# A change to a kernel

A Trainium2 kernel in raw Bass. Each change is traced through the code before it is run; then its result is given, and at the end why.

## The inputs

From the reference program:

~~~python
kernel_name = 'mk_xattn_seq_d1_seqx_r4_9a088f'
~~~

The reference program's inputs, by name, type and shape:

~~~text
x: float32 [2, 1024, 256]
ctx_768: float32 [2, 64, 192]
L0_xattn_ln1_g: float32 [256]
L0_xattn_ln1_b: float32 [256]
L0_xattn_ln2_g: float32 [256]
L0_xattn_ln2_b: float32 [256]
L0_xattn_ln3_g: float32 [256]
L0_xattn_ln3_b: float32 [256]
L0_xattn_sa_wq: float32 [256, 1024]
L0_xattn_sa_wk: float32 [256, 1024]
L0_xattn_sa_wv: float32 [256, 1024]
L0_xattn_sa_wo: float32 [1024, 256]
L0_xattn_sa_bo: float32 [256]
L0_xattn_ca_wq: float32 [256, 1024]
L0_xattn_ca_wk: float32 [192, 1024]
L0_xattn_ca_wv: float32 [192, 1024]
L0_xattn_ca_wo: float32 [1024, 256]
L0_xattn_ca_bo: float32 [256]
L0_xattn_ff_w1: float32 [256, 2048]
L0_xattn_ff_b1: float32 [2048]
L0_xattn_ff_w2: float32 [1024, 256]
L0_xattn_ff_b2: float32 [256]
~~~

## The kernel

This version passes the check below. Parts that the changes do not touch are left out, as marked.

~~~python
from contextlib import ExitStack
import concourse.bass as bass
from concourse import mybir
F32 = mybir.dt.float32
F32R = mybir.dt.float32r
ALU = mybir.AluOpType
ACT = mybir.ActivationFunctionType
AX = mybir.AxisListType.X
ds = bass.ds
P = 128
BANK = 512
EPS = 1e-5
def build_block(nc, x, cond, ln1_g, ln1_b, ln2_g, ln2_b, ln3_g, ln3_b, sa_wq, sa_wk, sa_wv, sa_wo, sa_bo,
                ca_wq, ca_wk, ca_wv, ca_wo, ca_bo, ff_w1, ff_b1, ff_w2, ff_b2, out):
    B, S, D = x.shape
    T, DC = cond.shape[1:]
    DA = sa_wq.shape[1]
    FF = ff_w2.shape[0]
    DH = 64
    NH = DA // DH
    NP = NH // 2
    NT = S // P
    KD = D // P
    NF = FF // P
    UP = 4
    NU = NP * UP
    UT = 4
    NPT = 4
    SCALE = float(DH) ** -0.5
    assert (B, S, D, T, DC, DA, FF) == (2, 1024, 256, 64, 192, 1024, 1024)
    with ExitStack() as ctx:
        def sb(name, shape, dt=F32):
            return ctx.enter_context(nc.sbuf_tensor(name, shape, dt))
        def sem(name):
            return ctx.enter_context(nc.semaphore(name))
        X = sb("X", [P, NT, D])
        hT = [sb("hT_hi", [P, KD, S], F32R), sb("hT_lo", [P, KD, S], F32R)]
        PR = sb("PR", [P, 2, UT, S])
        PT = [sb("PT_hi", [P, NPT, BANK], F32R), sb("PT_lo", [P, NPT, BANK], F32R)]
        QKT = sb("QKT", [P, 4, S], F32R)
        QKS = sb("QKS", [P, 6, S], F32R)
        VS = [sb(f"VS{h}", [P, NT, P], F32R) for h in range(2)]
        VX = sb("VX", [P, NT, P], F32R)
        WV_hi = sb("WV_hi", [P, KD, DA], F32R)
        OT = [sb("OT_hi", [P, BANK], F32R), sb("OT_lo", [P, BANK], F32R)]
# ... lines 46 to 51 left out
        ident = sb("ident", [P, P])
# ... lines 53 to 68 left out
        M_d = nc.dram_tensor("scratch_m", [2, B, P, KD, DA], F32, kind="Internal").ap()
        VW_d = nc.dram_tensor("scratch_vw", [2, B, P, NP, D], F32, kind="Internal").ap()
        V_d = nc.dram_tensor("scratch_v", [NH, P, NT, P], F32, kind="Internal").ap()
        SC = [ctx.enter_context(nc.psum_tensor(f"SC{i}", [P, 2 * BANK], F32)) for i in range(2)]
        TP = [ctx.enter_context(nc.psum_tensor(f"TP{i}", [P, BANK], F32)) for i in range(2)]
        PV = ctx.enter_context(nc.psum_tensor("PV", [P, BANK], F32))
        MISC = ctx.enter_context(nc.psum_tensor("MISC", [P, BANK], F32))
# ... lines 76 to 83 left out
        E = [PR[:, 1, i, :] for i in range(4)]
        G = [PR[:, 0, i, 0:BANK] for i in range(2)]
        U32 = [PR[:, 0, 2 + i, 0:BANK] for i in range(2)]
        WV = [WV_hi, QKS[:, 4:6, :]]
        vstage = [VS[0][:, :, :], VS[1][:, :, :], VX[:, :, :], QKS[:, 3, :].rearrange("p (k c) -> p k c", c=P)]
        NV = 2 * NT
# ... lines 90 to 92 left out
        m_x = sem("m_x"); m_out = sem("m_out"); m_cst = sem("m_cst"); m_cnd = sem("m_cnd")
        m_kv = sem("m_kv"); m_caq = sem("m_caq"); m_cao = sem("m_cao"); m_scr = [sem(f"m_scr{i}") for i in range(4)]
        m_w = sem("m_w"); m_wo = [sem("m_wo0"), sem("m_wo1")]; m_f = [sem("m_f0"), sem("m_f1")]
        m_qk = [sem("m_qk0"), sem("m_qk1")]; m_v = [sem("m_v0"), sem("m_v1")]
        m_m = sem("m_m"); m_vw = sem("m_vw")
        waited = sem("waited")
        p_id = sem("p_id"); p_blk = sem("p_blk")
        p_w = sem("p_w"); p_wo = [sem("p_wo0"), sem("p_wo1")]; p_f = sem("p_f"); p_wh = sem("p_wh")
# ... lines 101 to 104 left out
        s_sc = sem("s_sc"); d_max = sem("d_max"); a_exp = sem("a_exp"); d_rd = sem("d_rd")
        s_pt = sem("s_pt"); a_ph = sem("a_ph"); d_pl = sem("d_pl"); s_pv = sem("s_pv")
# ... lines 107 to 114 left out
        TERMS = [(0, 0), (0, 1), (1, 0)]
        PROJ = [("q", 0), ("k", 0), ("k", 1), ("q", 1)]
        NQ = len(PROJ)
        CHUNKS = 16
        def wait_apart(eng, signal, value):
            eng.wait_ge(signal, value)
            eng.sem_inc(waited, 1)
        block = ctx.enter_context(nc.Block())
        @block.sync
        def _(sp):
            def move(to, of, signal):
                sp.dma_start(to.bitcast(F32), of.bitcast(F32)).then_inc(signal, 16)
            def load_w(p):
                for m, w in enumerate((sa_wq, sa_wk)):
                    sp.dma_start(w_raw[:, m, :, :], w.rearrange("(k p) n -> p k n", p=P)[:, :, ds(p * P, P)])\
                      .then_inc(m_w, 16)
            def load_wo(h, p):
                for half in range(2):
                    sp.dma_start(wo_raw[h][64 * half:64 * half + 64, :], sa_wo[ds(p * P + 64 * h, 64), :])\
                      .then_inc(m_wo[h], 16)
            def place_qk(h):
                r = slice(64 * h, 64 * h + 64)
                for slot, (top, bottom) in enumerate(((0, 1), (2, 2), (3, 3))):
                    move(QKS[0:64, 3 * h + slot, :], QKT[r, top, :], m_qk[h])
                    move(QKS[64:128, 3 * h + slot, :], QKT[r, bottom, :], m_qk[h])
            def load_v(h, p):
                move(VS[h][:, :, :], V_d[ds(2 * p + h, 1)].rearrange("a p k c -> p (a k) c"), m_v[h])
            cw = lambda w: (w[0:P, :], w[P:DC, :])
# ... lines 143 to 169 left out
            with sp.Fori(0, B) as b:
                sp.wait_ge(s_pre, 25)
                sp.dma_start(X[:, :, :], x[ds(b, 1), :, :].rearrange("a (t p) d -> p (a t) d", p=P)).then_inc(m_x, 16)
                def moves(p, first, last):
                    g, U0 = b * NP + p, b * NU + p * UP
                    if not last:
                        wait_apart(sp, p_w, g + 2)
                        load_w_next(p)
                    if not first:
                        wait_apart(sp, s_pv, NT * U0)
                        load_v(1, p)
                    wait_apart(sp, p_wo[1], g + 1)
                    load_wo_next(1, p)
                    wait_apart(sp, p_wo[0], g + 1)
                    load_wo_next(0, p)
                    if last:
                        return
                    wait_apart(sp, d_qkv, NQ * (g + 1) + 4)
                    wait_apart(sp, s_sc, UT * (U0 + 2))
                    place_qk(0)
                    wait_apart(sp, s_sc, UT * (U0 + 4))
                    place_qk(1)
                    wait_apart(sp, s_pv, NT * (U0 + 2))
                    load_v(0, p + 1)
                def load_w_next(p):
                    nxt = p + 2
                    load_w(nxt if isinstance(nxt, int) and nxt < NP else (nxt % NP if isinstance(nxt, int) else nxt))
                def load_wo_next(h, p):
                    nxt = p + 1
                    load_wo(h, nxt % NP if isinstance(nxt, int) else nxt)
                wait_apart(sp, d_qkv, NQ * (b * NP) + NQ)
                place_qk(0)
                for i in range(NV):
                    wait_apart(sp, d_v, b * NV + i + 1)
                    move(V_d[8 * (i % 2):8 * (i % 2) + 8, :, i // 2, :].rearrange("h p c -> p h c"), vstage[i % 4], m_vst[i % 4])
                for i in range(4):
                    wait_apart(sp, m_vst[i], 16 * (NV // 4) * (b + 1))
                load_v(0, 0)
                load_v(1, 0)
                place_qk(1)
                wait_apart(sp, p_w, b * NP + 1)
                load_w(1)
                moves(0, True, False)
# ... lines 213 to 216 left out
                for i in range(NPT):
                    sp.wait_ge(m_scr[i], 64 * (16 // NPT))
                for h in range(2):
                    wait_apart(sp, m_qk[h], 96 * (b + 1) * NP)
                for l in range(2):
                    move(Mx[l], M_d[l, ds(b, 1)].rearrange("a p k n -> p (a k) n"), m_m)
                wait_apart(sp, s_sc, UT * NU * (b + 1))
                for l in range(2):
                    move(VWx[l], VW_d[l, ds(b, 1)].rearrange("a p n d -> p (a n) d"), m_vw)
# ... lines 226 to 231 left out
        def _(pool):
            def split(raw, hi, lo, count):
                nc.gpsimd.tensor_copy(hi, raw).then_inc(p_wh, 1)
                pool.wait_ge(p_wh, count)
                return nc.gpsimd.tensor_tensor(lo, raw, hi.bitcast(F32), ALU.subtract)
            nc.gpsimd.memset(ident[:, :], 0.0).then_inc(p_id, 1)
            pool.wait_ge(p_id, 1)
            nc.gpsimd.affine_select(out=ident[:, :], in_=ident[:, :], compare_op=ALU.not_equal, fill=1.0,
# ... lines 240 to 244 left out
            def load_chunk(c):
                stage = f_raw[:, c % 2, :]
                if c < 4:
                    dma = pool.dma_start(stage, sa_wv[P * (c // 2):P * (c // 2 + 1), BANK * (c % 2):BANK * (c % 2 + 1)])
                elif c < 12:
                    k, n = (c - 4) // 4, (c - 4) % 4
                    dma = pool.dma_start(stage, ff_w1[P * k:P * (k + 1), BANK * n:BANK * (n + 1)])
                else:
                    dma = pool.dma_start(stage.rearrange("p (f d) -> p f d", d=D),
                                         ff_w2[2 * P * (c - 12):2 * P * (c - 11), :].rearrange("(f p) d -> p f d", p=P))
                dma.then_inc(m_f[c % 2], 16)
            def chunk(l, c):
                if c < 4:
                    return WV[l][:, c // 2, BANK * (c % 2):BANK * (c % 2 + 1)]
                if c < 12:
                    return W1[l][:, (c - 4) // 4, BANK * ((c - 4) % 4):BANK * ((c - 4) % 4 + 1)]
                return W2[l][:, 2 * (c - 12):2 * (c - 11), :].rearrange("p f d -> p (f d)")
# ... lines 262 to 271 left out
            with pool.Fori(0, B) as b:
                def add_bias(i):
                    pool.wait_ge(d_z, NT * (3 * b + i + 1))
                    if i == 0:
                        pool.wait_ge(m_cst, 16 * 10)
                    nc.gpsimd.tensor_tensor(X[:, :, :], X[:, :, :],
                                            bias_row[:, i:i + 1, :].to_broadcast([P, NT, D]), ALU.add).then_inc(p_xb, 1)
                def split_wo(h, p, count):
                    g = b * NP + p
                    pool.wait_ge(m_wo[h], 32 * (g + 1))
                    if not (isinstance(p, int) and p == 0):
                        wait_apart(pool, s_op, 2 * UP * g - 4 * (1 - h))
                    else:
                        wait_apart(pool, d_z, NT * (3 * b + 1))
                    split(wo_raw[h][:, :], wo_s[h][0][:, :], wo_s[h][1][:, :], count).then_inc(p_wo[h], 1)
                def split_w(p, count):
                    g = b * NP + p
                    pool.wait_ge(m_w, 32 * (g + 1))
                    wait_apart(pool, s_qkv, NQ * g)
                    split(w_raw[:, :, :, :], w_s[0][:, :, :, :], w_s[1][:, :, :, :], count).then_inc(p_w, 1)
                per_b = 3 * NP + 4
# ... lines 293 to 303 left out
                pool.wait_ge(m_w, 32 * ((b + 1) * NP + 1))
                wait_apart(pool, s_qkv, NQ * (b + 1) * NP)
                split(w_raw[:, :, :, :], w_s[0][:, :, :, :], w_s[1][:, :, :, :], base + 3 * NP).then_inc(p_w, 1)
                add_bias(1)
                for t in range(NT):
                    C = b * NT + t
# ... lines 310 to 321 left out
        def _(pe):
# ... lines 323 to 359 left out
            def transpose_h(L):
                for n in range(4):
                    r, k = n // 2, n % 2
                    pe.wait_ge(d_z, NT * L + 4 * r + 4)
                    for i in range(4):
                        last = nc.tensor.transpose(SC[r][:, k * BANK + i * P:k * BANK + (i + 1) * P],
                                                   z[:, 4 * r + i, k * P:(k + 1) * P], ident[:, :])
                    last.then_inc(s_tr, 1)
            with pe.Fori(0, B) as b:
                def project(n, bank):
                    kind, half = PROJ[n]
                    m = "qk".index(kind)
                    for c, (l, r) in enumerate(TERMS):
                        for k in range(KD):
                            last = mm(bank[:, :], w_s[l][:, m, k, :], hT[r][:, k, half * BANK:(half + 1) * BANK],
                                      start=(c == 0 and k == 0), stop=(c == 2 and k == KD - 1))
                    last.then_inc(s_qkv, 1)
                def scores(tau):
                    h, qt = tau // 8 % 2, tau % 8
                    for half in range(2):
                        for l in range(2):
                            last = mm(SC[tau % 2][:, half * BANK:(half + 1) * BANK], QKS[:, 3 * h, qt * P:(qt + 1) * P],
                                      QKS[:, 3 * h + 1 + l, half * BANK:(half + 1) * BANK], start=(l == 0), stop=(l == 1))
                    last.then_inc(s_sc, 1)
                def attend(U, s, j):
                    h = s // 2
                    pe.wait_ge(d_pl, NT * U + j + 1)
                    for l in range(2):
                        last = mm(PV[:, :], VS[h][:, j, :], PT[l][:, j % NPT, :], start=(j == 0 and l == 0),
                                  stop=(j == NT - 1 and l == 1))
                    last.then_inc(s_pv, 1)
                def project_out(U, h, k):
                    for i in (2 * k, 2 * k + 1):
                        for c, (l, r) in enumerate(TERMS):
                            last = mm(MISC[:, D * (i % 2):D * (i % 2) + D], OT[l][:, i * P:(i + 1) * P],
                                      wo_s[h][r][:, :], start=(c == 0), stop=(c == 2))
                    last.then_inc(s_op, 1)
# ... lines 397 to 409 left out
                                      start=(c == 0 and k == 0), stop=(c == 2 and k == KD - 1))
                    last.then_inc(s_v, 1)
                pe.wait_ge(d_v, NV * (b + 1))
                pe.wait_ge(m_qk[0], 96 * (b * NP + 1))
                for tau in range(5):
                    if tau >= 2:
                        pe.wait_ge(a_exp, UT * NU * b + tau - 1)
                    scores(tau)
                def pair(p, first, last):
                    g, U0 = b * NP + p, b * NU + p * UP
                    for s in range(UP):
                        U = U0 + s
                        for j in range(NT):
                            if j == 0:
                                pe.wait_ge(a_exp, UT * U + UT)
                            if not (first and s == 0 and j < 2):
                                pe.wait_ge(d_pl, NT * U + j - 1)
                            for i in range(UT):
                                tr = nc.tensor.transpose(TP[j % 2][:, i * P:(i + 1) * P],
                                                         PR[:, s % 2, i, j * P:(j + 1) * P], ident[:, :])
                            tr.then_inc(s_pt, 1)
                            if j < 3 and not (first and s == 0):
                                attend(U - 1, (s - 1) % UP, j + 5)
                            if j == 4:
                                if s == 0:
                                    pe.wait_ge(m_v[0], 16 * (g + 1))
                                if s == 2:
                                    pe.wait_ge(m_v[1], 16 * (g + 1))
                                if not (first and s == 0):
                                    pe.wait_ge(d_ol, U)
                                attend(U, s, 0)
                            if j >= 4:
                                attend(U, s, j - 3)
                            tau = UT * s + 5 + j // 2
                            if j % 2 == 0 and not (last and tau >= 16):
                                pe.wait_ge(a_exp, UT * U0 + tau - 1)
                                if tau == 8:
                                    pe.wait_ge(m_qk[1], 96 * (g + 1))
                                if tau == 16:
                                    pe.wait_ge(m_qk[0], 96 * (g + 2))
                                scores(tau)
                            if j in (1, 3) and s < 2 and not last:
                                n = 2 * s + j // 2
                                if n == 0:
                                    pe.wait_ge(p_w, g + 2)
                                if j == 3 or (first and s < 2):
                                    pe.wait_ge(d_qkv, NQ * (g + 1) + n)
                                else:
                                    pe.wait_ge(d_x, 2 * U - 2)
                                project(n, MISC)
                            if j in (5, 7) and not (first and s == 0):
                                if j == 5:
                                    pe.wait_ge(d_ol, U)
                                    if s % 2 == 1:
                                        pe.wait_ge(p_wo[s // 2], g + 1)
                                    if s < 2 and not last:
                                        pe.wait_ge(d_qkv, NQ * (g + 1) + 2 * s + 2)
                                    elif not (first and s == 1):
                                        pe.wait_ge(d_x, 2 * U - 2)
                                else:
                                    pe.wait_ge(d_x, 2 * U - 1)
                                project_out(U - 1, (s - 1) % UP // 2, (j - 5) // 2)
                pair(0, True, False)
                with pe.Fori(1, NP - 1) as p:
                    pair(p, False, False)
                pair(NP - 1, False, True)
                UE = (b + 1) * NU
                for j in range(5, 8):
                    attend(UE - 1, 3, j)
                pe.wait_ge(d_ol, UE)
                for k in range(2):
                    pe.wait_ge(d_x, 2 * UE - 2 + k)
                    project_out(UE - 1, 1, k)
                transpose_h(3 * b + 1)
                pe.wait_ge(d_hl, 4 * (3 * b + 1) + 4)
                pe.wait_ge(m_m, 32 * (b + 1))
                for t in range(NT + 3):
                    C = b * NT + t
# ... lines 488 to 521 left out
                def ff_down(F, r, f):
                    pe.wait_ge(d_ul, F + 1)
                    for i in range(4):
                        bank = ((TP[0], TP[1]), (PV, MISC))[r][i // 2]
                        for c, (l, m) in enumerate(TERMS):
                            last = mm(bank[:, D * (i % 2):D * (i % 2) + D], PT[l][:, f % NPT, i * P:(i + 1) * P],
                                      W2[m][:, f, :], start=(f == 0 and c == 0 and i % 2 == 0),
                                      stop=(f == NF - 1 and c == 2), skip_group_check=True)
                    last.then_inc(s_w2, 1)
                for r in range(2):
                    for f in range(NF + 2):
                        F = b * 2 * NF + r * NF + f
# ... lines 534 to 546 left out
        def _(act):
            for i in range(16):
                bank = SC[i // 2 % 2][:, BANK * (i % 2):BANK * (i % 2 + 1)]
                act.wait_ge(s_pre, 10 + i)
                if i >= NPT:
                    act.wait_ge(m_scr[i % NPT], 64 * (i // NPT))
                nc.scalar.copy(PT[0][:, i % NPT, :], bank).then_inc(a_pre, 1)
            for i in range(NPT):
                act.wait_ge(m_scr[i], 64 * (16 // NPT))
            with act.Fori(0, B) as b:
                def norm(L):
                    act.wait_ge(d_mv, NT * (L + 1))
                    nc.scalar.activation(sd[:, :], mv[:, :, 1], ACT.Sqrt, bias=EPS).then_inc(a_sd, 1)
                    for n in range(4):
                        r, k = n // 2, n % 2
                        act.wait_ge(d_h, 4 * L + n + 1)
                        nc.scalar.copy(hT[0][:, k, r * BANK:(r + 1) * BANK], h32[:, k, r * BANK:(r + 1) * BANK]).then_inc(a_hh, 1)
                def split_qkv(g, n, bank):
                    kind, half = PROJ[n]
                    act.wait_ge(s_qkv, NQ * g + n + 1)
                    nc.scalar.mul(QKT[:, 2 * "qk".index(kind), half * BANK:(half + 1) * BANK], bank[:, :],
                                  SCALE if kind == "q" else 1.0).then_inc(a_qkv, 1)
                def exp(U0, tau):
                    u = tau // UT
                    act.wait_ge(d_max, UT * U0 + tau + 1)
                    nc.scalar.activation(PR[:, u % 2, tau % UT, :], SC[tau % 2][:, :], ACT.Exp,
                                         bias=nmax[:, tau % 4:tau % 4 + 1],
                                         accum_out=den[:, u % 2, tau % UT:tau % UT + 1]).then_inc(a_exp, 1)
                def split_out(U, first):
                    act.wait_ge(s_pv, NT * U + NT)
                    if not first:
                        act.wait_ge(s_op, 2 * U)
                    nc.scalar.copy(OT[0][:, :], PV[:, :]).then_inc(a_oh, 1)
                norm(3 * b)
                for n in range(NQ):
                    split_qkv(b * NP, n, (MISC, PV, TP[0], TP[1])[n])
                for i in range(NV):
                    act.wait_ge(s_v, b * NV + i + 1)
                    if i >= 4:
                        act.wait_ge(m_vst[i % 4], 16 * (b * (NV // 4) + i // 4))
                    nc.scalar.copy(vstage[i % 4][:, :, 0:DH],
                                   SC[i % 4 // 2][:, BANK * (i % 2):BANK * (i % 2 + 1)].rearrange("p (h d) -> p h d", d=DH))\
# ... lines 589 to 591 left out
                def pair(p, first, last):
                    g, U0 = b * NP + p, b * NU + p * UP
                    for s in range(UP):
                        U = U0 + s
                        for j in range(NT):
                            act.wait_ge(s_pt, NT * U + j + 1)
                            if not (first and s == 0 and j < NPT):
                                act.wait_ge(s_pv, NT * U + j - NPT + 1)
                            nc.scalar.copy(PT[0][:, j % NPT, :], TP[j % 2][:, :]).then_inc(a_ph, 1)
                            tau = UT * s + 5 + j // 2
                            if j % 2 == 1 and not (last and tau >= 16):
                                if j == 7:
                                    act.wait_ge(d_rd, U + 1)
                                exp(U0, tau)
                            if j == 3 and not (first and s == 0):
                                split_out(U - 1, first and s == 1)
                            if j in (2, 4) and s < 2 and not last:
                                n = 2 * s + j // 2 - 1
                                if n == 0:
                                    act.wait_ge(m_qk[1], 96 * (g + 1))
                                    act.wait_ge(m_qk[0], 96 * (g + 1))
                                split_qkv(g + 1, n, MISC)
                pair(0, True, False)
                with act.Fori(1, NP - 1) as p:
                    pair(p, False, False)
# ... lines 617 to 619 left out
                for t in range(NT + 2):
                    C = b * NT + t
                    if t < NT:
                        act.wait_ge(d_cs, C + 1)
                        nc.scalar.activation(E[t % 4], E[t % 4], ACT.Exp).then_inc(a_ce, 1)
                    if t >= 2:
                        for k in range(2):
                            act.wait_ge(s_ct, 2 * (C - 2) + k + 1)
                            if t >= 4:
                                act.wait_ge(s_co, C - 3)
                            nc.scalar.copy(PT[0][:, (2 * (t - 2) + k) % NPT, :], TP[k][:, :]).then_inc(a_ch, 1)
                norm(3 * b + 2)
                for r in range(2):
                    for f in range(NF + 1):
                        F = b * 2 * NF + r * NF + f
                        if f < NF:
                            act.wait_ge(s_ff, F + 1)
                            if r or f >= 2:
                                act.wait_ge(d_u, F - 1)
                            nc.scalar.activation(G[f % 2], SC[f % 2][:, 0:BANK], ACT.Gelu,
                                                 bias=b1[:, NF + f:NF + f + 1]).then_inc(a_g, 1)
                        if f >= 1:
                            act.wait_ge(d_u, F)
                            if r or f - 1 >= NPT:
                                act.wait_ge(s_w2, F - NPT)
                            nc.scalar.copy(PT[0][:, (f - 1) % NPT, :], U32[(f - 1) % 2]).then_inc(a_uh, 1)
        @block.vector
        def _(dve):
            V = nc.vector
            sub = ALU.subtract
            dve.wait_ge(s_pre, 1)
            V.tensor_copy(cndT[:, 0, :], MISC[:, 0:P])
            V.tensor_copy(cndT[0:DC - P, 1, :], MISC[0:DC - P, P:2 * P]).then_inc(d_pre, 1)
            dve.wait_ge(p_blk, 2)
            for m, blk in enumerate((kblk, vblk)):
# ... lines 655 to 662 left out
            for i in range(4):
                dve.wait_ge(s_pre, 6 + i)
                V.tensor_copy(wqT[:, 2 * i:2 * i + 2, :].rearrange("p n c -> p (n c)"),
                              (TP[0], TP[1], PV, MISC)[i][:, :]).then_inc(d_pre, 1)
            for i in range(16):
                bank = SC[i // 2 % 2][:, BANK * (i % 2):BANK * (i % 2 + 1)]
                dve.wait_ge(a_pre, i + 1)
                V.tensor_tensor(PT[1][:, i % NPT, :], bank, PT[0][:, i % NPT, :].bitcast(F32), sub).then_inc(d_pre, 1)
            with dve.Fori(0, B) as b:
                def norm(L, i):
# ... lines 673 to 680 left out
                    for t in range(NT):
                        V.tensor_scalar(z[:, t, :], X[:, t, :], mv[:, t, 0:1], rs[:, t:t + 1], sub, ALU.mult).then_inc(d_z, 1)
                    for n in range(5):
                        r, k = n // 2, n % 2
# ... lines 685 to 688 left out
                        if n >= 1:
                            r, k = (n - 1) // 2, (n - 1) % 2
                            dve.wait_ge(a_hh, 4 * L + n)
                            V.tensor_tensor(hT[1][:, k, r * BANK:(r + 1) * BANK], h32[:, k, r * BANK:(r + 1) * BANK],
                                            hT[0][:, k, r * BANK:(r + 1) * BANK].bitcast(F32), sub).then_inc(d_hl, 1)
                def split_qkv(g, n, bank):
                    kind, half = PROJ[n]
                    dve.wait_ge(a_qkv, NQ * g + n + 1)
                    m, cols = 2 * "qk".index(kind), slice(half * BANK, (half + 1) * BANK)
                    V.scalar_tensor_tensor(QKT[:, m + 1, cols], bank[:, :], SCALE if kind == "q" else 1.0,
                                           QKT[:, m, cols].bitcast(F32), ALU.mult, sub).then_inc(d_qkv, 1)
                def rowmax(U0, tau, fresh):
                    dve.wait_ge(s_sc, UT * U0 + tau + 1)
                    if not fresh:
                        dve.wait_ge(a_exp, UT * U0 + tau - 3)
                    V.tensor_reduce(nmax[:, tau % 4:tau % 4 + 1], SC[tau % 2][:, :], AX, ALU.max, negate=True).then_inc(d_max, 1)
                def split_out(U):
                    dve.wait_ge(a_oh, U + 1)
                    V.tensor_tensor(OT[1][:, :], PV[:, :], OT[0][:, :].bitcast(F32), sub).then_inc(d_ol, 1)
                def add_out(U, s, k):
                    dve.wait_ge(s_op, 2 * U + k + 1)
                    for i in (2 * k, 2 * k + 1):
                        t = UT * (s % 2) + i
                        last = V.scalar_tensor_tensor(X[:, t, :], MISC[:, D * (i % 2):D * (i % 2) + D],
                                                      rden[:, s % 2, i:i + 1], X[:, t, :], ALU.mult, ALU.add)
                    last.then_inc(d_x, 1)
                dve.wait_ge(m_x, 16 * (b + 1))
                dve.wait_ge(m_cst, 160)
# ... lines 717 to 719 left out
                for i in range(NV):
                    dve.wait_ge(a_v, b * NV + i + 1)
                    V.tensor_tensor(vstage[i % 4][:, :, DH:P],
                                    SC[i % 4 // 2][:, BANK * (i % 2):BANK * (i % 2 + 1)].rearrange("p (h d) -> p h d", d=DH),
                                    vstage[i % 4][:, :, 0:DH].bitcast(F32), sub).then_inc(d_v, 1)
                for tau in range(5):
                    rowmax(b * NU, tau, tau < 4)
                dve.wait_ge(p_xb, 3 * b + 1)
                def pair(p, first, last):
                    g, U0 = b * NP + p, b * NU + p * UP
                    for s in range(UP):
                        U = U0 + s
                        for j in range(NT):
                            dve.wait_ge(a_ph, NT * U + j + 1)
                            V.tensor_tensor(PT[1][:, j % NPT, :], TP[j % 2][:, :], PT[0][:, j % NPT, :].bitcast(F32),
                                            sub).then_inc(d_pl, 1)
                            tau = UT * s + 5 + j // 2
                            if j % 2 == 0 and not (last and tau >= 16):
                                rowmax(U0, tau, False)
                            if j == 1:
                                dve.wait_ge(a_exp, UT * U + UT)
                                if not (first and s < 2):
                                    dve.wait_ge(d_x, 2 * U - 2)
                                V.reciprocal(rden[:, s % 2, :], den[:, s % 2, :]).then_inc(d_rd, 1)
                            if j == 0 and not (first and s < 2):
                                add_out(U - 2, (s - 2) % UP, 1)
                            if j == 3 and not (first and s == 0):
                                split_out(U - 1)
                            if j in (2, 4) and s < 2 and not last:
                                split_qkv(g + 1, 2 * s + j // 2 - 1, MISC)
                            if j == 6 and not (first and s == 0):
                                add_out(U - 1, (s - 1) % UP, 0)
                pair(0, True, False)
                with dve.Fori(1, NP - 1) as p:
                    pair(p, False, False)
                pair(NP - 1, False, True)
                add_out((b + 1) * NU - 2, 2, 1)
                split_out((b + 1) * NU - 1)
                for k in range(2):
                    add_out((b + 1) * NU - 1, 3, k)
                dve.wait_ge(d_x, 2 * NU * (b + 1))
                norm(3 * b + 1, 1)
                dve.wait_ge(p_xb, 3 * b + 2)
                for t in range(NT + 3):
                    C = b * NT + t
                    if t < NT:
                        ps3 = SC[t % 2][:, :].rearrange("p (h k) -> p h k", k=T)
                        bc = lambda v: v[:, t % 2, :].rearrange("p (h a) -> p h a", a=1).to_broadcast([P, NH, T])
                        dve.wait_ge(s_cs, C + 1)
                        V.tensor_reduce(cmax[:, t % 2, :], ps3, AX, ALU.max).then_inc(d_cm, 1)
                        dve.wait_ge(d_cm, C + 1)
                        if t >= 4:
                            dve.wait_ge(s_ct, 2 * (C - 3))
                        V.tensor_tensor(E[t % 4].rearrange("p (h k) -> p h k", k=T), ps3, bc(cmax), sub).then_inc(d_cs, 1)
                    if 1 <= t < NT + 1:
                        dve.wait_ge(a_ce, C)
# ... lines 776 to 781 left out
                    if 2 <= t < NT + 2:
                        for k in range(2):
                            dve.wait_ge(a_ch, 2 * (C - 2) + k + 1)
                            slot = (2 * (t - 2) + k) % NPT
                            V.tensor_tensor(PT[1][:, slot, :], TP[k][:, :], PT[0][:, slot, :].bitcast(F32), sub).then_inc(d_cl, 1)
                    if t >= 3:
                        dve.wait_ge(s_co, C - 2)
                        V.tensor_tensor(X[:, t - 3, :], (PV, MISC)[(t - 3) % 2][:, 0:D], X[:, t - 3, :], ALU.add).then_inc(d_cx, 1)
                dve.wait_ge(d_cx, NT * (b + 1))
                norm(3 * b + 2, 2)
                dve.wait_ge(p_xb, 3 * b + 3)
                for r in range(2):
                    for f in range(NF + 1):
                        F = b * 2 * NF + r * NF + f
# ... lines 796 to 801 left out
                        if f >= 1:
                            dve.wait_ge(a_uh, F)
                            V.tensor_tensor(PT[1][:, (f - 1) % NPT, :], U32[(f - 1) % 2],
                                            PT[0][:, (f - 1) % NPT, :].bitcast(F32), sub).then_inc(d_ul, 1)
                    dve.wait_ge(s_w2, NF * (2 * b + r + 1))
                    for i in range(2):
                        xs = X[:, 4 * r + 2 * i:4 * r + 2 * i + 2, :].rearrange("p t d -> p (t d)")
                        V.tensor_tensor(xs, ((TP[0], TP[1]), (PV, MISC))[r][i][:, :], xs, ALU.add).then_inc(d_fx, 1)
_INS = ['x', 'ctx_768'] + ['L0_xattn_' + n for n in (
    'ln1_g', 'ln1_b', 'ln2_g', 'ln2_b', 'ln3_g', 'ln3_b', 'sa_wq', 'sa_wk', 'sa_wv', 'sa_wo', 'sa_bo',
    'ca_wq', 'ca_wk', 'ca_wv', 'ca_wo', 'ca_bo', 'ff_w1', 'ff_b1', 'ff_w2', 'ff_b2')]
_OUTS = [((2, 1024, 256), 'float32')]
def kernel(**inputs):
# ... lines 815 to 820 left out
    for name in _INS:
        a = _np.ascontiguousarray(inputs[name])
        arrays[f"in_{name}_dram"] = a
        args.append(nc.dram_tensor(f"in_{name}_dram", a.shape, _mybir.dt.from_np(a.dtype), kind="ExternalInput").ap())
    for i, (shape, dtype) in enumerate(_OUTS):
        dt = _mybir.dt.from_np(_np.dtype(dtype))
        args.append(nc.dram_tensor(f"out_{i}_dram", shape, dt, kind="ExternalOutput").ap())
# ... lines 828 to 832 left out
~~~

## The check

Each version is built for the chip and then run in the instruction-level simulator with its race detector on. The run must end, and the outputs must be finite and agree with the reference within bounds. A version can fail by a data race, a semaphore race, a deadlock, NaN or inf, wrong values, a read of memory that it has not written, or a refusal by the build. The simulator fills memory that was never written with NaN and refuses most reads of bytes that still belong to an earlier tile.

## Change 1, to the kernel above

~~~diff
--- before.py
+++ after.py
@@ -93,7 +93,7 @@
         m_x = sem("m_x"); m_out = sem("m_out"); m_cst = sem("m_cst"); m_cnd = sem("m_cnd")
         m_kv = sem("m_kv"); m_caq = sem("m_caq"); m_cao = sem("m_cao"); m_scr = [sem(f"m_scr{i}") for i in range(4)]
         m_w = sem("m_w"); m_wo = [sem("m_wo0"), sem("m_wo1")]; m_f = [sem("m_f0"), sem("m_f1")]
-        m_qk = [sem("m_qk0"), sem("m_qk1")]; m_v = [sem("m_v0"), sem("m_v1")]
+        m_qk = [sem("m_qk0"), sem("m_qk1")]; m_q1 = [sem("m_q10"), sem("m_q11")]; m_v = [sem("m_v0"), sem("m_v1")]
         m_m = sem("m_m"); m_vw = sem("m_vw")
         waited = sem("waited")
         p_id = sem("p_id"); p_blk = sem("p_blk")
@@ -132,11 +132,14 @@
                 for half in range(2):
                     sp.dma_start(wo_raw[h][64 * half:64 * half + 64, :], sa_wo[ds(p * P + 64 * h, 64), :])\
                       .then_inc(m_wo[h], 16)
-            def place_qk(h):
+            def place_q(h, half, signal):
+                r, cols = slice(64 * h, 64 * h + 64), slice(half * BANK, (half + 1) * BANK)
+                move(QKS[0:64, 3 * h, cols], QKT[r, 0, cols], signal)
+                move(QKS[64:128, 3 * h, cols], QKT[r, 1, cols], signal)
+            def place_k(h):
                 r = slice(64 * h, 64 * h + 64)
-                for slot, (top, bottom) in enumerate(((0, 1), (2, 2), (3, 3))):
-                    move(QKS[0:64, 3 * h + slot, :], QKT[r, top, :], m_qk[h])
-                    move(QKS[64:128, 3 * h + slot, :], QKT[r, bottom, :], m_qk[h])
+                move(QKS[0:64, 3 * h + 1:3 * h + 3, :], QKT[r, 2:4, :], m_qk[h])
+                move(QKS[64:128, 3 * h + 1:3 * h + 3, :], QKT[r, 2:4, :], m_qk[h])
             def load_v(h, p):
                 move(VS[h][:, :, :], V_d[ds(2 * p + h, 1)].rearrange("a p k c -> p (a k) c"), m_v[h])
             cw = lambda w: (w[0:P, :], w[P:DC, :])
@@ -184,11 +187,16 @@
                     load_wo_next(0, p)
                     if last:
                         return
+                    wait_apart(sp, d_qkv, NQ * (g + 1) + 3)
+                    wait_apart(sp, s_sc, UT * (U0 + 2))
+                    place_k(0)
+                    place_q(0, 0, m_qk[0])
                     wait_apart(sp, d_qkv, NQ * (g + 1) + 4)
-                    wait_apart(sp, s_sc, UT * (U0 + 2))
-                    place_qk(0)
+                    place_q(0, 1, m_q1[0])
                     wait_apart(sp, s_sc, UT * (U0 + 4))
-                    place_qk(1)
+                    place_k(1)
+                    place_q(1, 0, m_qk[1])
+                    place_q(1, 1, m_q1[1])
                     wait_apart(sp, s_pv, NT * (U0 + 2))
                     load_v(0, p + 1)
                 def load_w_next(p):
@@ -198,7 +206,9 @@
                     nxt = p + 1
                     load_wo(h, nxt % NP if isinstance(nxt, int) else nxt)
                 wait_apart(sp, d_qkv, NQ * (b * NP) + NQ)
-                place_qk(0)
+                place_k(0)
+                place_q(0, 0, m_qk[0])
+                place_q(0, 1, m_q1[0])
                 for i in range(NV):
                     wait_apart(sp, d_v, b * NV + i + 1)
                     move(V_d[8 * (i % 2):8 * (i % 2) + 8, :, i // 2, :].rearrange("h p c -> p h c"), vstage[i % 4], m_vst[i % 4])
@@ -206,7 +216,9 @@
                     wait_apart(sp, m_vst[i], 16 * (NV // 4) * (b + 1))
                 load_v(0, 0)
                 load_v(1, 0)
-                place_qk(1)
+                place_k(1)
+                place_q(1, 0, m_qk[1])
+                place_q(1, 1, m_q1[1])
                 wait_apart(sp, p_w, b * NP + 1)
                 load_w(1)
                 moves(0, True, False)
@@ -217,7 +229,8 @@
                 for i in range(NPT):
                     sp.wait_ge(m_scr[i], 64 * (16 // NPT))
                 for h in range(2):
-                    wait_apart(sp, m_qk[h], 96 * (b + 1) * NP)
+                    wait_apart(sp, m_qk[h], 64 * (b + 1) * NP)
+                    wait_apart(sp, m_q1[h], 32 * (b + 1) * NP)
                 for l in range(2):
                     move(Mx[l], M_d[l, ds(b, 1)].rearrange("a p k n -> p (a k) n"), m_m)
                 wait_apart(sp, s_sc, UT * NU * (b + 1))
@@ -410,8 +423,10 @@
                                       start=(c == 0 and k == 0), stop=(c == 2 and k == KD - 1))
                     last.then_inc(s_v, 1)
                 pe.wait_ge(d_v, NV * (b + 1))
-                pe.wait_ge(m_qk[0], 96 * (b * NP + 1))
-                for tau in range(5):
+                pe.wait_ge(m_qk[0], 64 * (b * NP + 1))
+                for tau in range(6):
+                    if tau == 4:
+                        pe.wait_ge(m_q1[0], 32 * (b * NP + 1))
                     if tau >= 2:
                         pe.wait_ge(a_exp, UT * NU * b + tau - 1)
                     scores(tau)
@@ -419,62 +434,61 @@
                     g, U0 = b * NP + p, b * NU + p * UP
                     for s in range(UP):
                         U = U0 + s
-                        for j in range(NT):
-                            if j == 0:
+                        for jj in range(NT // 2):
+                            if jj == 0:
                                 pe.wait_ge(a_exp, UT * U + UT)
-                            if not (first and s == 0 and j < 2):
-                                pe.wait_ge(d_pl, NT * U + j - 1)
-                            for i in range(UT):
-                                tr = nc.tensor.transpose(TP[j % 2][:, i * P:(i + 1) * P],
-                                                         PR[:, s % 2, i, j * P:(j + 1) * P], ident[:, :])
-                            tr.then_inc(s_pt, 1)
-                            if j < 3 and not (first and s == 0):
-                                attend(U - 1, (s - 1) % UP, j + 5)
-                            if j == 4:
-                                if s == 0:
-                                    pe.wait_ge(m_v[0], 16 * (g + 1))
-                                if s == 2:
-                                    pe.wait_ge(m_v[1], 16 * (g + 1))
+                            for j in (2 * jj, 2 * jj + 1):
+                                if not (first and s == 0 and j < 2):
+                                    pe.wait_ge(d_pl, NT * U + j - 1)
+                                for i in range(UT):
+                                    tr = nc.tensor.transpose(TP[j % 2][:, i * P:(i + 1) * P],
+                                                             PR[:, s % 2, i, j * P:(j + 1) * P], ident[:, :])
+                                tr.then_inc(s_pt, 1)
+                            if jj == 0 and not (first and s == 0):
+                                attend(U - 1, (s - 1) % UP, NT - 2)
+                                attend(U - 1, (s - 1) % UP, NT - 1)
+                            if jj == 1:
+                                if s % 2 == 0:
+                                    pe.wait_ge(m_v[s // 2], 16 * (g + 1))
                                 if not (first and s == 0):
                                     pe.wait_ge(d_ol, U)
-                                attend(U, s, 0)
-                            if j >= 4:
-                                attend(U, s, j - 3)
-                            tau = UT * s + 5 + j // 2
-                            if j % 2 == 0 and not (last and tau >= 16):
+                            if jj >= 1:
+                                attend(U, s, 2 * jj - 2)
+                                attend(U, s, 2 * jj - 1)
+                            tau = UT * s + 6 + jj
+                            if not (last and tau >= 16):
                                 pe.wait_ge(a_exp, UT * U0 + tau - 1)
-                                if tau == 8:
-                                    pe.wait_ge(m_qk[1], 96 * (g + 1))
-                                if tau == 16:
-                                    pe.wait_ge(m_qk[0], 96 * (g + 2))
+                                if tau in (8, 16):
+                                    pe.wait_ge(m_qk[tau // 8 % 2], 64 * (g + tau // 8))
+                                if tau in (12, 20) or first and tau == 6:
+                                    pe.wait_ge(m_q1[tau // 8 % 2], 32 * (g + max(tau // 8, 1)))
                                 scores(tau)
-                            if j in (1, 3) and s < 2 and not last:
-                                n = 2 * s + j // 2
+                            if jj in (0, 3) and s < 2 and not last:
+                                n = 2 * s + jj // 3
                                 if n == 0:
                                     pe.wait_ge(p_w, g + 2)
-                                if j == 3 or (first and s < 2):
+                                if n in (0, 1, 3) and not (first and s == 0):
+                                    pe.wait_ge(d_x, 2 * U)
+                                elif n > 0:
                                     pe.wait_ge(d_qkv, NQ * (g + 1) + n)
-                                else:
-                                    pe.wait_ge(d_x, 2 * U - 2)
                                 project(n, MISC)
-                            if j in (5, 7) and not (first and s == 0):
-                                if j == 5:
-                                    pe.wait_ge(d_ol, U)
+                            if jj in (1, 2) and not (first and s == 0):
+                                if jj == 1:
                                     if s % 2 == 1:
                                         pe.wait_ge(p_wo[s // 2], g + 1)
-                                    if s < 2 and not last:
-                                        pe.wait_ge(d_qkv, NQ * (g + 1) + 2 * s + 2)
-                                    elif not (first and s == 1):
+                                    if s < 3 and not last:
+                                        pe.wait_ge(d_qkv, NQ * (g + 1) + (1, 3, 4)[s])
+                                    else:
                                         pe.wait_ge(d_x, 2 * U - 2)
                                 else:
                                     pe.wait_ge(d_x, 2 * U - 1)
-                                project_out(U - 1, (s - 1) % UP // 2, (j - 5) // 2)
+                                project_out(U - 1, (s - 1) % UP // 2, jj - 1)
                 pair(0, True, False)
                 with pe.Fori(1, NP - 1) as p:
                     pair(p, False, False)
                 pair(NP - 1, False, True)
                 UE = (b + 1) * NU
-                for j in range(5, 8):
+                for j in (NT - 2, NT - 1):
                     attend(UE - 1, 3, j)
                 pe.wait_ge(d_ol, UE)
                 for k in range(2):
@@ -593,24 +607,26 @@
                     g, U0 = b * NP + p, b * NU + p * UP
                     for s in range(UP):
                         U = U0 + s
-                        for j in range(NT):
-                            act.wait_ge(s_pt, NT * U + j + 1)
-                            if not (first and s == 0 and j < NPT):
-                                act.wait_ge(s_pv, NT * U + j - NPT + 1)
-                            nc.scalar.copy(PT[0][:, j % NPT, :], TP[j % 2][:, :]).then_inc(a_ph, 1)
-                            tau = UT * s + 5 + j // 2
-                            if j % 2 == 1 and not (last and tau >= 16):
-                                if j == 7:
+                        for jj in range(NT // 2):
+                            if not last and ((s < 2 and jj == 1) or (1 <= s < 3 and jj == 0)):
+                                n = 2 * s - 1 + jj
+                                if n == 0:
+                                    for h in range(2):
+                                        act.wait_ge(m_qk[h], 64 * (g + 1))
+                                        act.wait_ge(m_q1[h], 32 * (g + 1))
+                                split_qkv(g + 1, n, MISC)
+                            for j in (2 * jj, 2 * jj + 1):
+                                act.wait_ge(s_pt, NT * U + j + 1)
+                                if not (first and s == 0 and j < NPT):
+                                    act.wait_ge(s_pv, NT * U + j - NPT + 1)
+                                nc.scalar.copy(PT[0][:, j % NPT, :], TP[j % 2][:, :]).then_inc(a_ph, 1)
+                            if jj == 0 and not (first and s == 0):
+                                split_out(U - 1, first and s == 1)
+                            tau = UT * s + 5 + jj
+                            if not (last and tau >= 16):
+                                if jj == 3:
                                     act.wait_ge(d_rd, U + 1)
                                 exp(U0, tau)
-                            if j == 3 and not (first and s == 0):
-                                split_out(U - 1, first and s == 1)
-                            if j in (2, 4) and s < 2 and not last:
-                                n = 2 * s + j // 2 - 1
-                                if n == 0:
-                                    act.wait_ge(m_qk[1], 96 * (g + 1))
-                                    act.wait_ge(m_qk[0], 96 * (g + 1))
-                                split_qkv(g + 1, n, MISC)
                 pair(0, True, False)
                 with act.Fori(1, NP - 1) as p:
                     pair(p, False, False)
@@ -722,38 +738,36 @@
                     V.tensor_tensor(vstage[i % 4][:, :, DH:P],
                                     SC[i % 4 // 2][:, BANK * (i % 2):BANK * (i % 2 + 1)].rearrange("p (h d) -> p h d", d=DH),
                                     vstage[i % 4][:, :, 0:DH].bitcast(F32), sub).then_inc(d_v, 1)
-                for tau in range(5):
+                for tau in range(6):
                     rowmax(b * NU, tau, tau < 4)
                 dve.wait_ge(p_xb, 3 * b + 1)
                 def pair(p, first, last):
                     g, U0 = b * NP + p, b * NU + p * UP
                     for s in range(UP):
                         U = U0 + s
-                        for j in range(NT):
-                            dve.wait_ge(a_ph, NT * U + j + 1)
-                            V.tensor_tensor(PT[1][:, j % NPT, :], TP[j % 2][:, :], PT[0][:, j % NPT, :].bitcast(F32),
-                                            sub).then_inc(d_pl, 1)
-                            tau = UT * s + 5 + j // 2
-                            if j % 2 == 0 and not (last and tau >= 16):
-                                rowmax(U0, tau, False)
-                            if j == 1:
+                        for jj in range(NT // 2):
+                            if not last and ((s < 2 and jj == 1) or (1 <= s < 3 and jj == 0)):
+                                split_qkv(g + 1, 2 * s - 1 + jj, MISC)
+                            if jj >= 2 and not (first and s == 0):
+                                add_out(U - 1, (s - 1) % UP, jj - 2)
+                            for j in (2 * jj, 2 * jj + 1):
+                                dve.wait_ge(a_ph, NT * U + j + 1)
+                                V.tensor_tensor(PT[1][:, j % NPT, :], TP[j % 2][:, :], PT[0][:, j % NPT, :].bitcast(F32),
+                                                sub).then_inc(d_pl, 1)
+                            if jj == 0:
+                                if not (first and s == 0):
+                                    split_out(U - 1)
                                 dve.wait_ge(a_exp, UT * U + UT)
                                 if not (first and s < 2):
                                     dve.wait_ge(d_x, 2 * U - 2)
                                 V.reciprocal(rden[:, s % 2, :], den[:, s % 2, :]).then_inc(d_rd, 1)
-                            if j == 0 and not (first and s < 2):
-                                add_out(U - 2, (s - 2) % UP, 1)
-                            if j == 3 and not (first and s == 0):
-                                split_out(U - 1)
-                            if j in (2, 4) and s < 2 and not last:
-                                split_qkv(g + 1, 2 * s + j // 2 - 1, MISC)
-                            if j == 6 and not (first and s == 0):
-                                add_out(U - 1, (s - 1) % UP, 0)
+                            tau = UT * s + 6 + jj
+                            if not (last and tau >= 16):
+                                rowmax(U0, tau, False)
                 pair(0, True, False)
                 with dve.Fori(1, NP - 1) as p:
                     pair(p, False, False)
                 pair(NP - 1, False, True)
-                add_out((b + 1) * NU - 2, 2, 1)
                 split_out((b + 1) * NU - 1)
                 for k in range(2):
                     add_out((b + 1) * NU - 1, 3, k)
~~~

### Trace

1. Hunks in order.
 - Semaphores: `m_q1` (two) is added.
 - sync helpers: `place_qk` becomes `place_q(h, half, signal)` (two DMAs) and `place_k(h)` (two DMAs over slots 3h+1..3h+2).
 - sync `moves`: head 0's K and first Q half go after `d_qkv` +3, the second Q half after +4; head 1 follows after `s_sc`.
 - sync prologue and tail: the same split; tail waits become 64 on `m_qk` and 32 on `m_q1`.
 - PE prologue: six score tiles instead of five.
 - PE `pair`: steps of two j; attends lag by one step; scores start at tau = 4s+6; `project` moves to jj 0 and 3, `project_out` to jj 1 and 2, both in MISC; waits on `d_x`, `d_qkv`, `d_ol` are rewritten.
 - ACT `pair`: `split_qkv`, `split_out` and `exp` move to the jj grid.
 - DVE: six initial `rowmax`; `add_out(U-1, ..., jj-2)` at jj 2 and 3; the trailing `add_out(NU-2, 2, 1)` is removed.

2. DMA counts. Per pair and head, `place_k` gives 32 and `place_q(h,0,m_qk[h])` gives 32, so `m_qk` rises by 64; `place_q(h,1,m_q1[h])` gives 32. The waits 64*(g+1), 64*(g+2), 32*(g+1) and 32*(g+2) are full totals, which is what the Trainium skill's DMA page asks of a wait that must mean landed data. `QKS[0:64, 3h+1:3h+3, :]` and `QKT[r, 2:4, :]` are both 64 by 2 by 1024, partitions in dim 0 only. Slots 1 and 2 receive k hi and k lo on both halves, as before. Legal and equal.

3. Can `place_k(0)` at `d_qkv` +3 read K too early? `PROJ` is q0, k0, k1, q1, so three increments cover both K halves and the first Q half. `wait_apart(sp, s_sc, UT * (U0 + 2))` means head 0's eight score tiles are done, so QKS 0..2 are free. Closed by those two lines. ACT rewrites QKT only after `m_qk` 64*(g+1) and `m_q1` 32*(g+1) on both heads, at its n == 0.

4. The prologue. `scores(5)` waits `a_exp` 4, so exp 3 has left SC[1]; tau 4 waits `m_q1[0]` 32. `rowmax` 5 waits `a_exp` 2, which frees nmax column 1. ACT's prologue exps are partly left out; its pair starts at tau 5, so five earlier ones are implied.

5. Pair 0, s = 0 (g=0, U=0). PE jj=0 waits `a_exp` 4, transposes 0 and 1, skips the attend, scores tau 6 after `a_exp` 5, then projects n=0 with no MISC wait: the prologue's MISC values were consumed before `d_v` was reached on the same DVE stream. ACT and DVE split n=0 at jj=1. PE jj=1 transposes 2 and 3 after `d_pl` 1 and 2, attends 0 and 1. At jj=3, n=1 waits `d_qkv` 4+1, already supplied by the jj=1 split. No blockage.

6. Pair 0, s = 1 (U=1). PE jj=0: attends 6 and 7 of unit 0, scores tau 10, then n=2 waits `d_qkv` 6. The n=1 split stands at the head of ACT and DVE jj=0, before the copies, so it arrives. jj=1: `d_ol` 1 comes from `split_out(0)` at the end of DVE jj=0; then `project_out(0,0,0)` waits `d_qkv` 7, from the n=2 split at DVE jj=1. jj=2: `d_x` 1 from `add_out(0,0,0)` at the start of DVE jj=2. jj=3: n=3 is in (0,1,3), so `d_x` 2U = 2 is asked; `project_out(0,0,1)` has been issued at jj=2 and DVE's `add_out` k=1 stands at the head of jj=3. Here the wait can be met, because the step is jj=3.

7. Pair 0, s = 2 and 3. s=2 jj=1 waits `d_qkv` 8, from the n=3 split at jj=0. s=3 jj=1 waits `d_x` 4, given by unit 1's two adds during s=2. PT slots: the ACT copy of j waits `s_pv` 8U+j-3, which for j=4 is 8U+1, the first attend at jj=1. TP waits `d_pl` 8U+j-1. After s=3, `project_out` has run for units 0, 1 and 2: `s_op` = 6 and `d_x` = 6. Unit 3's output projection is left for the next pair.

8. The first trip of the middle loop: p=1, g=1, U0=4, s=0, U=4. PE jj=0 waits `a_exp` 20, transposes 0 and 1, attends 6 and 7 of unit 3, then scores tau 6. Then `if jj in (0, 3) and s < 2 and not last` holds with n = 0. After `p_w` 3, the line `if n in (0, 1, 3) and not (first and s == 0): pe.wait_ge(d_x, 2 * U)` applies, since first is False. It asks `d_x` >= 8. Which adds make 8? Each unit gives two, so units 0..3 must all be added.

9. Who can supply the seventh and eighth? Only `add_out(U - 1, ..., jj - 2)` in DVE unit 4 at jj 2 and 3, and the one for k=0 begins with `dve.wait_ge(s_op, 2 * U + k + 1)` with U=3, that is `s_op` 7. `s_op` 7 comes from `project_out(3, 1, 0)`, which PE issues at jj=1 of unit 4, after the blocked `project` at jj=0. So PE waits for an add that waits for a matmul later in PE's own stream.

10. Does another line break the cycle? `d_x` is incremented only by `add_out`, whose remaining other calls follow `pair(NP - 1, ...)`. The old DVE code put the k=1 add at j=0 of two units later and the old PE wait was 2U-2; 2U-2 = 6 would have been met here, 8 is not. DVE itself also cannot reach jj=2: its copies 2 and 3 wait for ACT, whose jj=1 `split_qkv(g+1, 0, MISC)` waits `s_qkv` from the blocked project. No way out, on any schedule.

11. Remaining places. In the middle pair n=1 and n=3 at jj=3 ask 2U after both adds, which would be met. The tail drops `add_out(NU-2, 2, 1)` consistently, since s=3 now performs it at jj=3. `m_q1` at tau 12 and 20 is reached after its placements.

12. Forecast: pair 0 appears ordered, with no race found before unit 4. PE then stops at `d_x` >= 8 while `d_x` stays at 6, in the first middle trip of the first batch. The hang is certain and met first.

Verdict before the run: it deadlocks (chance of passing: 3 in 100).

### Result

The version deadlocked.

~~~text
DeadlockException: Deadlock detected!
simulate(): machine quiescent with 19 timeline(s) still parked — deadlock:
  Core 0: DVE waits for ACT, ACT waits for PE, PE waits for DVE.
  The program has branches, so an instruction said to be still to come may never run.
  Core 0: DVE is stuck at I-6074 (TensorScalarPtr, kernel.py:714): a_qkv (Sem159) is 8 and must be >= 9. ACT I-4116 (Activation, kernel.py:581) adds 1 on each pass of its loop, and ACT is stuck in that loop at I-4602; 11 more instructions would add to it.
  Core 0: ACT is 
~~~

## Trying a fix

Steps 8 to 10 found it. DVE's `a_qkv` 8, wanted 9, is `split_qkv(2, 0, MISC)`, starved by the blocked projection; the ACT text is cut. For n = 0, the last MISC reader is unit U-2's second add, so `2 * U - 2` suffices; n = 1, 3 keep `2 * U`.

~~~diff
--- before.py
+++ after.py
@@ -469,5 +469,5 @@
                                     pe.wait_ge(p_w, g + 2)
                                 if n in (0, 1, 3) and not (first and s == 0):
-                                    pe.wait_ge(d_x, 2 * U)
+                                    pe.wait_ge(d_x, 2 * U - (2 if n == 0 else 0))
                                 elif n > 0:
                                     pe.wait_ge(d_qkv, NQ * (g + 1) + n)
~~~

At U = 4 the wait asks 6, which step 7 supplies, and the `n = 0` projection still follows every earlier MISC reader. Unit U-1's output then waits `d_qkv` for that split, and `n = 1` waits for both adds. PT, TP, PV and the score tiles recount cleanly over pair boundaries. The remaining risk is a race hidden by the hang, chiefly at the new Q and K placements or in ACT's left-out tail, which likely still splits the last unit. Chance of passing: 88 in 100.

The patched version passed the check.

The pass confirms that the lower wait breaks the cycle and that the Q and K placements raise no race behind it; the patched version was not run on a chip. It cures the fault, adds no order, and keeps every part of the change. No other printed place needs mending. The forecast's remark on ACT's tail guesses at left-out lines, and the run shows only that this tail works with the rest.

## Why change 1 failed

The deciding rule comes from the code: an in-order stream cannot wait on its own later work. Before the change, `pe.wait_ge(d_x, 2 * U - 2)` guarded this projection, and unit U-1's output projection came after it. The semaphore counts are the same on a chip, which would hang too (not run).

The trace in hindsight. The forecast was right and by the real cause. Steps 8 and 9 decided it, and both hold. Step 6 is loose in one place: `split_out(0)` is not at the end of DVE jj=0 but after its two copies, before the reciprocal and `rowmax`, which changes nothing here. Step 10 names DVE's copies 2 and 3 as held by ACT; that dependence exists, though the message shows DVE stopping earlier, at its own `split_qkv` at the head of jj=1. Step 4 leans on the left-out ACT exps, and step 5 on MISC being drained before unit 0, where the DVE prologue lines are partly left out. The hang left all that follows it untested. The printed message is cut before it gives the line at which PE stands; that it is this wait rests on the count and on the patched version, which differs only there and passed. That pass also bears out steps 3 and 11 on the placements and the removed tail `add_out`. No second fault showed.

To carry over. When work is moved in a software-pipelined loop or a wait in it is renumbered, count which increments can arrive without any later instruction of the waiting engine, in the peeled trips and in the first steady trip, and compare that with the wait.
